# A change to a kernel

A Trainium2 kernel in raw Bass. Each change is traced through the code before it is run; then its result is given, and at the end why.

## The inputs

From the reference program:

~~~python
kernel_name = 'mk_gps_d1_gnn_r8_cc8d86'
~~~

The reference program's inputs, by name, type and shape:

~~~text
x: float32 [1250, 512]
src: int32 [41250]
dst: int32 [41250]
L0_gnn_lin_W: float32 [512, 512]
L0_gnn_lin_b: float32 [512]
L0_gnn_lin_a: float32 [512]
L0_gnn_conv_W1: float32 [2, 512, 512]
L0_gnn_conv_b1: float32 [2, 512]
L0_gnn_conv_a: float32 [2]
L0_gnn_conv_W2: float32 [2, 512, 512]
L0_gnn_conv_b2: float32 [2, 512]
L0_gnn_bn_gamma: float32 [2, 512]
L0_gnn_bn_beta: float32 [2, 512]
L0_mix_w_qkv: float32 [512, 1536]
L0_mix_w_out: float32 [512, 512]
L0_mix_b_out: float32 [512]
L0_mix_ln_scale: float32 [512]
L0_ffn_gfc1_w: float32 [512, 512]
L0_ffn_gfc1_b: float32 [512]
L0_ffn_gfc2_w: float32 [8, 512]
L0_ffn_gfc2_b: float32 [8]
L0_ffn_W1: float32 [256, 512]
L0_ffn_b1: float32 [256]
L0_ffn_W2: float32 [512, 256]
L0_ffn_b2: float32 [512]
L0_ffn_ln_g: float32 [512]
L0_ffn_ln_b: float32 [512]
L0_ffn_tv_W1: float32 [8, 256, 512]
L0_ffn_tv_b1: float32 [8, 256]
L0_ffn_tv_W2: float32 [8, 512, 256]
L0_ffn_tv_b2: float32 [8, 512]
L0_ffn_tv_ln_g: float32 [8, 512]
L0_ffn_tv_ln_b: float32 [8, 512]
~~~

## The kernel

This version passes the check below. Parts that the changes do not touch are left out, as marked.

~~~python
from contextlib import ExitStack
import concourse.bass as bass
from concourse import mybir
F32 = mybir.dt.float32
F16 = mybir.dt.float16
I32 = mybir.dt.int32
ALU = mybir.AluOpType
ACT = mybir.ActivationFunctionType
AX = mybir.AxisListType
N, D, H, F, E, L, EDGES = 1250, 512, 8, 256, 8, 2, 41250
DH = D // H
P = 125
# ... lines 13 to 15 left out
KB = D // 128
FB = F // 128
CH = 2 * P
J = N // CH
# ... lines 20 to 30 left out
OHS = 4 * KB * CH + 5 * D + 96
# ... lines 32 to 36 left out
TURN = {"xn": 0, "mix": HT, "bn": HT + 1, "x2": HT + 1 + 3 * L, "out": 2 * HT + 1 + 3 * L}
BN_PARTS = ((0, 2), (2, 3), (3, 4))
S_X, S_W, S_H, S_K, S_Q, S_M = 16.0, 256.0, 1 / 16, 256.0, 1024.0, 256.0
S_XW = 1 / (S_X * S_W)
COL = {}
for _name, _n in (("lin_b", 4), ("lin_a", 4), ("b1", 8), ("b2", 8), ("gamma", 8), ("beta", 8), ("conv_a", 2),
                  ("gfc1_b", 4), ("ffn_b1", 2), ("tv_b1", 16), ("gfc2_b", 8), ("gfc2_bc", 1)):
    COL[_name] = (sum(n for _, n in COL.values()), _n)
NCOL = sum(n for _, n in COL.values())
# ... lines 46 to 53 stand in the diff
Q_FIRST, KN_LAG = 7, 2
QV = [("q", _t) for _t in range(Q_FIRST)]
for _t in range(T):
    QV += [("v", _t)] + ([("q", Q_FIRST + _t)] if Q_FIRST + _t < T else [])
assert len(QV) == 2 * T and 2 * (Q_FIRST - KN_LAG) == T
USES = {
    "z": [("qv", 2 * T, "dve", 0), ("ctx", 2, "dve", 1), ("m", KB, "dve", 1)],
    "n": [("mix", T, "dve", 0), ("ffn2", T, "dve", 0)],
    "t": [("lin", 20, "act", 0), ("k", 20, "dve", 0), ("agg0", 20, "act", 0), ("down0", 20, "act", 0),
# ... lines 63 to 69 left out
def before(family, phase, who=None, high=False):
    total = 0
    for name, uses, by, hi in USES[family]:
        if name == phase:
            return total
        if (who is None or by == who) and (hi or not high):
            total += uses
# ... lines 77 to 85 left out
def first_window(phase):
    at = 0
    for name, n in WINDOWS.items():
        if name == phase:
            return at
        at += n
    raise KeyError(phase)
assert sum(WINDOWS.values()) == NWIN and J == HT
# ... lines 94 to 96 left out
def gps_block(nc, dram):
    with ExitStack() as ctx:
        def sb(name, shape, dt=F32):
            return ctx.enter_context(nc.sbuf_tensor(name, shape, dt))
        def sem(name):
            return ctx.enter_context(nc.semaphore(name))
        ps = ctx.enter_context(nc.psum_tensor("ps", [128, 8, 512], F32))
        def bank(family, slot):
            if family == "t":
                return ps[:, slot, 0:CH]
            return ps[:, {"z": 0, "n": 0, "x": 4, "y": 6}[family] + slot, :]
        x = sb("x", [P, T, D])
        r1 = sb("r1", [128, T * D])
        r2 = sb("r2", [128, T * D])
        r3 = sb("r3", [128, T * D])
        late = sb("late", [128, 2 * T * D + N * T // 2])
        r4, r5 = late[:, 0:T * D], late[:, T * D:2 * T * D]
        adj = late[0:P, 2 * T * D:].bitcast(F16).rearrange("p (h d) -> p h d", h=T)
# ... lines 115 to 129 left out
        mm = r5[:, 0:KB * D].bitcast(F16).rearrange("p (h k n) -> p h k n", h=2, k=KB)
# ... lines 131 to 133 left out
        hid_t = tr16(r2, FB)
        centred = nat32(r1)
        squares = r4[0:P, 0:2 * D].rearrange("p (b c) -> p b c", b=2)
        tv = late[:, 0:2 * E * KB * F].rearrange("p (w e n) -> p w e n", w=2, e=E)
        stage = sb("stage", [128, KB * D])
        wm32 = stage[:, :].rearrange("p (w n) -> p w n", w=2)
        wslot = sb("wslot", [128, SLOTS, 2, KB, D], F16)
        wm16 = wslot[:, 2].rearrange("p h k n -> p (h k n)").rearrange("p (w h n) -> p w h n", w=2, h=2)
        w1m = wm16[:, 0].rearrange("p h (k f) -> p h k f", k=KB)
        w2m = wm16[:, 1].rearrange("p h (k c) -> p h k c", k=FB)
        assert WEIGHTS.index("gate") % SLOTS == 0
        ohs = sb("ohs", [128, OHS], F16)
        oh_s = ohs[0:P, 0:2 * OH_S].rearrange("p (b c s) -> p b c s", b=2, c=WC)
        oh_d = ohs[0:P, 2 * OH_S:2 * (OH_S + OH_D)].rearrange("p (b c n) -> p b c n", b=2, c=WC)
# ... lines 148 to 155 stand in the diff
        lo_b = ohs[0:P, OHS - (T - LO_TILES) * N:].rearrange("p (h d) -> p h d", h=T - LO_TILES)
        ident = sb("ident", [128, 128])
        cols = sb("cols", [128, NCOL])
        rows = sb("rows", [P, 2, D])
        keys = sb("keys", [P, KEYS])
        sources = sb("sources", [P, KEYS, RUN], F16)
        heads = sb("heads", [P, KEYS])
        iota_mem = sb("iota", [P, 2 * D], F16)
        iota_d = iota_mem[:, 0:SPAN].rearrange("p (d h) -> p d h", h=T)
# ... lines 165 to 197 left out
        g_part, g_terms = stat[:, 64:64 + E], stat[:, 80:80 + E * KB].rearrange("p (e k) -> p e k", e=E)
        gcol = sb("gcol", [128, E])
        grow = heads[0:E, 0:P]
        b1m = sb("b1m", [128, FB])
        gfc2 = sb("gfc2", [128, KB, E])
        prep = late[:, 2 * T * D:]
# ... lines 204 to 210 left out
        lin_neg = prep[:, 3000:3000 + KB * CH].rearrange("p (m n) -> p m n", m=KB)
# ... lines 212 to 216 left out
        got_tvrow, got_wm, got_tv, got_ln = sem("got_tvrow"), sem("got_wm"), sem("got_tv"), sem("got_ln")
# ... lines 218 to 238 left out
        g_ready, g_col, g_vec, diag_ready, b1_done, b2_sum, b2_added, b2_split, b2_ready = sems(
            "g_ready", "g_col", "g_vec", "diag_ready", "b1_done", "b2_sum", "b2_added", "b2_split", "b2_ready")
        merged, pe_merged, wm_high, wm_split = sems("merged", "pe_merged", "wm_high", "wm_split")
# ... lines 242 to 272 left out
        def load_x(queue, pair):
            for lo, hi in ((0, P16), (P16, P)):
                queue.dma_start(x[lo:hi, 2 * pair:2 * pair + 2, :], dram["x"][lo:hi, 2 * pair:2 * pair + 2, :]).then_inc(got_x[pair], 16)
        block = ctx.enter_context(nc.Block())
        @block.sync
        def _(sp):
            load_x(sp, 0)
            sp.dma_start(stage[:, :], dram["w_lin"]).then_inc(got_w, 16)
            load_x(sp, 1)
            load_x(sp, 2)
            sp.dma_start(cols[:, :], dram["cols"]).then_inc(got_cols, 16)
            load_x(sp, 3)
            load_x(sp, 4)
            for lo, hi in ((0, P16), (P16, P)):
                sp.dma_start(ints[lo:hi], dram["edges"][lo:hi]).then_inc(got_edges, 16)
                sp.dma_start(heads_i[lo:hi], dram["heads"][lo:hi]).then_inc(got_edges, 16)
            sp.dma_start(gfc2[:, :, :], dram["gfc2"]).then_inc(got_tvrow, 16)
            for i, name in enumerate(WEIGHTS[1:], 1):
                if i == 1:
                    sp.wait_ge(lin_low, KB)
                else:
                    sp.wait_ge(w_split, i - 1)
                sp.dma_start(stage[:, :], dram["w_" + name]).then_inc(got_w, 16)
                if i == 1:
                    for lo, hi in ((0, P16), (P16, P)):
                        sp.dma_start(rows[lo:hi, 0:2, :], dram["mix_rows"][lo:hi]).then_inc(got_rows, 16)
            sp.wait_ge(mixed, T)
            sp.dma_start(rows[:, :, :], dram["ln_rows"][:, 0:2]).then_inc(got_ln, 16)
            sp.wait_ge(adj_ready, 1)
            sp.dma_start(b2_row, dram["ln_rows"][:, 2]).then_inc(got_ln, 16)
            sp.wait_ge(tmp_free, KB + KB * J * L)
            sp.dma_start(tvrow, dram["tv_rows"]).then_inc(got_tvrow, 16)
# ... lines 305 to 312 stand in the diff
                for lo, hi in ((0, P16), (P16, P)):
                    sp.dma_start(dram["out"][lo:hi, t, :], x2_nat[lo:hi, t, :]).then_inc(stored, 16)
            sp.wait_ge(stored, 32 * T)
        @block.tensor
        def _(pe):
            for f in USES:
                pe.sem_inc(free[f, "act"], RING[f])
                pe.sem_inc(free[f, "dve"], RING[f])
# ... lines 321 to 324 left out
            def window(phase, i):
# ... lines 326 to 328 left out
                _, at = nc.values_load_multi_w_load_instructions(
# ... lines 330 to 332 left out
                nc.tensor.matmul(ps[:, 6 + slot, 0:WK], zeros[:, :], iota_mem[:, 0:WK], start=True, stop=False)
                pe.wait_ge(oh_ready, w + 1)
                for c in range(WC):
                    mm_ = nc.tensor.matmul(ps[:, 6 + slot, bass.ds(at[c], SPAN)], oh_s[:, slot, c, :], oh_d[:, slot, c, :],
# ... lines 337 to 355 left out
            def down(layer):
                w = weight(f"down{layer}")
                with pe.Fori(0, BY_CHUNK) as j:
                    pe.wait_ge(tmp_free, KB + KB * J * layer + KB * j + KB)
                    product_chunk(f"down{layer}", w, a_t, j, bass.ts(j, CH))
                if layer:
                    pe.wait_ge(got_tvrow, 32)
                    for r in range(2):
                        wait_bank(pe, "x", "rows", r, r)
                        nc.tensor.matmul(bank("x", r)[0:P, :], ones[0:E, 0:P], tvrow[:, r, :], start=True, stop=True
                                         ).then_inc(full["x"], 1)
                for i, (m, j) in enumerate(DOWN):
                    if i >= ENDS:
                        pe.wait_ge(tmp_free, KB + KB * J * layer + KB * j + KB)
                        product(f"down{layer}", i, i % KB, w, m, a_t, slice(j * CH, (j + 1) * CH))
# ... lines 371 to 392 left out
            def flip_tile_to_t(family, phase, src, t):
                wait_bank(pe, family, phase, t, t % 2)
                for m in range(KB):
                    mm_ = nc.tensor.transpose(bank(family, t % 2)[:, m * P:(m + 1) * P],
                                              src[:, t, m * 128:(m + 1) * 128], ident[0:P, 0:P])
                mm_.then_inc(full[family], 1)
            def flip_tile_to_nat(family, phase, src, t, ready=None):
                wait_bank(pe, family, phase, t, t % 2)
                for m in range(KB):
                    if ready:
                        ready(m)
                    mm_ = nc.tensor.transpose(bank(family, t % 2)[0:P, m * 128:(m + 1) * 128],
                                              src[:, m, t * P:(t + 1) * P], ident[:, :])
# ... lines 406 to 470 left out
            for t in range(T):
# ... lines 472 to 480 left out
                if t == T - 4:
                    pe.wait_ge(chk_ready, 1)
                    nc.tensor.matmul(ps[0:1, 6, 0:2], ones[0:P, 0:1], chk[:, 0:2], start=True, stop=True).then_inc(chk_sum, 1)
# ... lines 484 to 491 left out
            def gather(layer, general):
# ... lines 493 to 500 left out
                if layer:
                    chunk_sums(0, slice(0, CH), [T - 1])
                with pe.Fori(layer, J) as j:
                    chunk_sums(j, bass.ts(j, CH), range(T))
            def layers(general):
                for layer in range(L):
# ... lines 507 to 509 left out
                    else:
                        wait_weight(pe, "up1")
                        for t in range(T + 2):
                            if t < T:
                                up_tile(1, t)
                            if t >= 2:
                                wait_done(pe, "x", "up1", t - 1)
                                for m in range(KB if t < T + 1 else 0):
                                    if t == 2:
                                        wait_bank(pe, "t", "agg1", m, m)
                                    add_tiles(1, m, [t - 2], lambda h: adj[:, h], slice(0, CH), start=True)
# ... lines 521 to 523 left out
            with pe.If(is_rare):
                with pe.Fori(0, NWIN) as w:
                    pe.wait_ge(g_low, w + 1)
                    nc.tensor.matmul(ps[0:P, 6, 0:WK], general[:, 2, 0:P], general[:, 2, P:], start=True, stop=False)
                    with pe.Fori(0, COLS // 2) as c:
                        pe.wait_ge(g_oh, w * (COLS // 2) + c + 2)
                        for b in range(2):
                            mm_ = nc.tensor.matmul(ps[0:P, 6, 0:WK], general[:, b, 0:P], general[:, b, P:],
                                                   start=False, stop=False)
                        mm_.then_inc(g_used, 1)
                    nc.tensor.matmul(ps[0:P, 6, 0:WK], general[:, 2, 0:P], general[:, 2, P:], start=False, stop=True
# ... lines 535 to 551 left out
            for g in range(HT):
                wait_done(pe, "x", "x2", 2 * g + 2)
                for m in range(KB):
                    product("gate", KB * g + m, m, weight("gate"), m, x2_t, slice(g * CH, (g + 1) * CH))
                    if m == 1 and g + 1 < HT:
                        flip_x2(g + 1)
                if g + 3 < HT:
                    flip_gnn(g + 3)
            pe.wait_ge(g_ready, 1)
            wait_bank(pe, "x", "g", 0, 0)
# ... lines 562 to 589 stand in the diff
            pe.wait_ge(b2_ready, 2)
            natural("ffn2", hid_t, w2m, blocks=FB, ready=lambda i: pe.wait_ge(tmp_free, KB + 2 * KB * J + J + i + 1),
# ... lines 592 to 598 stand in the diff
            def scale_weight(name):
                i = WEIGHTS.index(name)
                act.wait_ge(got_w, 16 * (i + 1))
                nc.scalar.activation(stage[:, :], stage[:, :], ACT.Copy, scale=S_W).then_inc(w_scaled, 1)
            def high_weight(name, scale=1.0):
                i = WEIGHTS.index(name)
                if scale == 1.0:
                    act.wait_ge(w_scaled, i - 1)
                else:
                    act.wait_ge(got_w, 16 * (i + 1))
                wait_slot(act, i)
                nc.scalar.activation(wslot[:, i % SLOTS, 0].rearrange("p k n -> p (k n)"), stage[:, :], ACT.Copy, scale=scale
# ... lines 611 to 614 left out
            def window(phase, i):
                w = first_window(phase) + i
                act.wait_ge(adj_full, w + 3)
                nc.scalar.activation(adj[:, :, w * WIN:(w + 1) * WIN], ps[0:P, 6 + w % 2, 0:WK].rearrange("p (d h) -> p h d", h=T),
                                     ACT.Copy, accum_out=adj_sum[:, w:w + 1]).then_inc(adj_freed, 1)
            def deviations(lo, hi, turn, rows_=P, scaled=0):
                act.wait_ge(var_ready, turn + 1)
                nc.scalar.activation(std[0:rows_, lo:hi], mv[0:rows_, lo:hi, 1], ACT.Sqrt,
                                     bias=eps[0:rows_, scaled:scaled + 1], scale=S_X ** -2 if scaled == 1 else 1.0
                                     ).then_inc(std_ready, 1)
            def high_tile_nat(family, phase, dst, scale, t, slot):
                wait_full(act, family, phase, t)
                nc.scalar.activation(dst[:, 0, t, :], bank(family, slot)[0:P, :], ACT.Copy, scale=scale
                                     ).then_inc(high[family], 1)
            def normalize(dst, src, t):
                nc.scalar.activation(dst[:, t, :], src[:, t, :], ACT.Identity, bias=shift[0:P, t:t + 1],
                                     scale=rstd[0:P, t:t + 1]).then_inc(ln_done, 1)
            def high_tile_t(phase, dst, t, scale=1.0):
                wait_full(act, "x", phase, t)
                nc.scalar.activation(dst[:, 0, :, t * P:(t + 1) * P],
                                     bank("x", t % 2)[:, 0:KB * P].rearrange("p (k n) -> p k n", k=KB), ACT.Copy,
                                     scale=scale).then_inc(high["x"], 1)
            def high_lin(m):
                act.wait_ge(got_w, 16)
                nc.scalar.activation(quarter(wslot[:, 0, 0].rearrange("p k n -> p (k n)"), m), quarter(stage[:, :], m), ACT.Copy,
                                     scale=S_W).then_inc(lin_high, 1)
            def lin_blocks(j, blocks):
                chunk = slice(j * CH, (j + 1) * CH)
                for m in blocks:
# ... lines 644 to 646 left out
                    nc.scalar.activation(lin_neg[:, m, :], bank("t", m), ACT.Relu, bias=lin_minus[:, m:m + 1], scale=-1 / S_W)
                    nc.scalar.activation(lin_t[:, m, chunk], bank("t", m), ACT.Relu, bias=lin_bias[:, m:m + 1], scale=1 / S_W
                                         ).then_inc(free["t", "act"], 1)
            def high_in(j, blocks):
                chunk = slice(j * CH, (j + 1) * CH)
                for m in blocks:
                    act.wait_ge(lin_out, KB * j + m + 1)
                    nc.scalar.activation(in_t[:, 0, m, chunk], lin_t[:, m, chunk], ACT.Copy).then_inc(in_high, 1)
# ... lines 655 to 699 left out
            for m in range(KB):
                nc.scalar.activation(k_t[:, m, :], k_t[:, m, :], ACT.Exp, bias=kneg[:, m:m + 1],
                                     accum_out=ksum[:, m:m + 1]).then_inc(k_exp, 1)
            for i, (kind, t) in enumerate(QV):
                if kind == "q":
# ... lines 705 to 708 left out
                    nc.scalar.activation(q_nat[:, t, :], q_nat[:, t, :], ACT.Exp, scale=S_XW).then_inc(q_exp, 1)
# ... lines 710 to 713 left out
                else:
                    wait_full(act, "z", "qv", i)
                    nc.scalar.activation(v_nat[:, 0, t, :], bank("z", i % 4)[0:P, :], ACT.Copy, scale=1 / S_W).then_inc(v_high, 1)
# ... lines 717 to 730 left out
            for p in range(KB):
                wait_full(act, "z", "m", p)
                nc.scalar.activation(mm[:, 0, p, :], bank("z", p), ACT.Identity, scale=krec[:, p:p + 1]).then_inc(high["z"], 1)
# ... lines 734 to 746 left out
            with act.If(is_rare):
                with act.Fori(0, NWIN) as w:
                    act.wait_ge(g_full, w + 1)
                    nc.scalar.activation(adj[:, :, bass.ts(w, WIN)], ps[0:P, 6, 0:WK].rearrange("p (d h) -> p h d", h=T),
                                         ACT.Copy).then_inc(g_high, 1)
            nc.scalar.preload_act_table(ACT.Sqrt)
            act.wait_ge(bias_ready, 1)
            def product_out(layer, j, m):
                wait_full(act, "t", f"agg{layer}", KB * j + m)
                act.wait_ge(tmp_free, KB * (J * layer + j) + m + 1)
                nc.scalar.activation(act_tmp[:, m, :], bank("t", m), ACT.Identity, bias=bias_a[:, KB * layer + m:KB * layer + m + 1],
                                     scale=S_H / S_X).then_inc(free["t", "act"], 1)
            def top(layer, j, m):
                act.wait_ge(prelu_out, KB * (J * layer + j) + m + 1)
                nc.scalar.activation(a_t[:, 0, m, j * CH:(j + 1) * CH], act_tmp[:, m, :], ACT.Copy).then_inc(hid_high, 1)
# ... lines 762 to 767 left out
            def hidden(i):
# ... lines 769 to 771 left out
                for out in (hid_t[:, 0, m, j * CH:(j + 1) * CH], act_tmp[:, i % KB, :]):
                    last = nc.scalar.activation(out, bank("t", i % KB), ACT.Relu, bias=b1m[:, m:m + 1], scale=1 / S_W)
                last.then_inc(free["t", "act"], 1)
            def scaled_chunk(g, lo=0, hi=KB):
                chunk = slice(g * CH, (g + 1) * CH)
                for m in range(lo, hi):
                    nc.scalar.activation(gnn_t[:, m, chunk], gnn_t[:, m, chunk], ACT.Identity, bias=bn_shift[:, m:m + 1],
                                         scale=bn_scale[:, m:m + 1]).then_inc(layer_out, 1)
            def high_in1(j, lo=0, hi=KB):
                chunk = slice(j * CH, (j + 1) * CH)
                for m in range(lo, hi):
                    nc.scalar.activation(in_t[:, 0, m, chunk], gnn_t[:, m, chunk], ACT.Relu, bias=bn_shift[:, m:m + 1],
                                         scale=bn_scale[:, m:m + 1]).then_inc(in_high, 1)
            for layer in range(L):
# ... lines 786 to 793 left out
                def down_out(lo, hi):
                    for i in range(lo, hi):
                        m, j = DOWN[i]
                        wait_full(act, "t", f"down{layer}", i)
                        nc.scalar.activation(gnn_t[:, m, j * CH:(j + 1) * CH], bank("t", i % KB), ACT.Identity,
                                             bias=col("b2", KB * layer + m), scale=1 / (S_W * S_H)).then_inc(free["t", "act"], 1)
# ... lines 800 to 838 left out
            def gate_out(g, lo, hi):
                for m in range(lo, hi):
                    wait_full(act, "t", "gate", KB * g + m)
                    nc.scalar.activation(bank("t", m), bank("t", m), ACT.Relu, bias=col("gfc1_b", m), scale=S_XW,
                                         accum_out=gsum[:, m, g:g + 1]).then_inc(free["t", "act"], 1)
# ... lines 844 to 853 left out
            high_x2(0)
            scaled_chunk(3)
            for g in range(HT):
                if g + 1 < HT:
                    normalize_x2(g + 1)
                gate_out(g, 0, 2)
                if g + 1 < HT:
                    high_x2(g + 1)
# ... lines 862 to 871 stand in the diff
                nc.scalar.activation(w1m[:, 0, :, columns], wm32[:, 0, :].rearrange("p (k f) -> p k f", k=KB)[:, :, columns],
                                     ACT.Copy, scale=S_W).then_inc(wm_high, 1)
            def high_w2(h):
                act.wait_ge(merged, merged_at(FB + h))
                part = slice(h * D, (h + 1) * D)
# ... lines 877 to 888 stand in the diff
                        act.wait_ge(centre_done, t + 1)
                        act.wait_ge(norm_ready, TURN["out"] + u + 1)
                        nc.scalar.activation(centred[:, t, :], centred[:, t, :], ACT.Copy, scale=rstd[0:P, t:t + 1]
                                             ).then_inc(ln_done, 1)
            for u, tiles in enumerate(UNITS):
                act.wait_ge(minus_ready, u + 1)
                for t in tiles:
                    last = nc.scalar.activation(squares[:, t % 2], x2_nat[:, t, :], ACT.Square, bias=row_minus[:, t:t + 1],
                                                accum_out=row_square[:, t:t + 1])
                last.then_inc(squared, 1)
                act.wait_ge(squared, u + 1)
                part = slice(tiles[0], tiles[-1] + 1)
                nc.scalar.activation(std[0:P, part], row_square[:, part], ACT.Sqrt, bias=eps[0:P, 2:3], scale=1 / D
# ... lines 902 to 905 left out
        def _(dve):
            steps = [0]
            def then(ins):
                ins.then_inc(dve_step, 1)
                steps[0] += 1
                dve.wait_ge(dve_step, steps[0])
            column = []
            def first_columns(w):
                _, at = nc.values_load_multi_w_load_instructions(
                    window_at[0:1, w:min(w + AT_ONCE, NWIN)], engines=[mybir.EngineType.DVE], min_val=0, max_val=COLS,
                    skip_runtime_bounds_check_because="a count of at most COLS heads, less one, and not below zero")
                column.extend(at)
            def window(phase, i):
                w = first_window(phase) + i
                slot, at = w % 2, column[w]
                dve.wait_ge(adj_full, w + 1)
                nc.vector.tensor_scalar(base[:, slot], heads[:, bass.ds(at, LOADED)], float(WK * w), float(WK * w + WK - SPAN),
                                        ALU.max, ALU.min).then_inc(base_ready, 1)
                nc.vector.tensor_tensor(oh_s[:, slot].rearrange("p c (s r) -> p c s r", r=RUN),
                                        iota_s.unsqueeze(1).to_broadcast([P, WC, 128 // RUN, RUN]),
                                        sources[:, bass.ds(at, WC), :].unsqueeze(2).to_broadcast([P, WC, 128 // RUN, RUN]),
                                        ALU.is_equal)
                dve.wait_ge(base_ready, w + 1)
                nc.vector.tensor_scalar(offsets[0:1, slot, :], base[0:1, slot], float(-WK * w), None, ALU.add
                                        ).then_inc(off_ready, 1)
                nc.vector.tensor_tensor(rel[:, slot], keys[:, bass.ds(at, WC)].unsqueeze(2).to_broadcast([P, WC, T]),
# ... lines 932 to 939 left out
            def low(out, src, hi, scale=1.0):
                if isinstance(scale, float) and scale == 1.0:
                    return nc.vector.tensor_tensor(out, src, hi, ALU.subtract)
                return nc.vector.scalar_tensor_tensor(out, src, scale, hi, ALU.mult, ALU.subtract)
            def low_tile_nat(family, phase, dst, scale, t, slot):
                wait_high(dve, family, phase, t)
                low(dst[:, 1, t, :], bank(family, slot)[0:P, :], dst[:, 0, t, :], scale).then_inc(free[family, "dve"], 1)
# ... lines 947 to 950 left out
            def normalizer(lo, hi, turn):
                dve.wait_ge(std_ready, turn + 1)
                then(nc.vector.reciprocal(rstd[0:P, lo:hi], std[0:P, lo:hi]))
                nc.vector.scalar_tensor_tensor(shift[0:P, lo:hi], mv[0:P, lo:hi, 0], -1.0, rstd[0:P, lo:hi], ALU.mult,
                                               ALU.mult).then_inc(norm_ready, 1)
            def pair_statistics(src, g):
                for t in (2 * g, 2 * g + 1):
                    last = nc.vector.bn_stats(stat[0:P, 6 * t:6 * t + 6], src[:, t, :])
                then(last)
                aggregate(2 * g, 2 * g + 2)
            def low_tile_t(phase, dst, t, scale=1.0):
                wait_high(dve, "x", phase, t)
                tile = slice(t * P, (t + 1) * P)
                low(dst[:, 1, :, tile], bank("x", t % 2)[:, 0:KB * P].rearrange("p (k n) -> p k n", k=KB), dst[:, 0, :, tile],
                    scale).then_inc(free["x", "dve"], 1)
# ... lines 966 to 978 left out
            def high_lin(m):
                dve.wait_ge(got_w, 16)
                then(nc.vector.tensor_scalar(quarter(wslot[:, 0, 0].rearrange("p k n -> p (k n)"), m), quarter(stage[:, :], m),
# ... lines 982 to 990 left out
            def lin_chunk(j):
                chunk = slice(j * CH, (j + 1) * CH)
                for m in range(KB):
                    wait_done(dve, "t", "lin", KB * j + m + 1)
                    nc.vector.scalar_tensor_tensor(lin_t[:, m, chunk], lin_neg[:, m, :], lin_minus[:, KB + m:KB + m + 1],
                                                   lin_t[:, m, chunk], ALU.mult, ALU.add).then_inc(lin_out, 1)
# ... lines 997 to 1012 left out
            nc.vector.tensor_scalar(lin_bias[:, :], col("lin_b", 0, KB), S_X, None, ALU.mult).then_inc(lin_neg_ready, 1)
# ... lines 1014 to 1039 left out
            nc.vector.tensor_scalar(first[:, 1:2], first[:, 1:2], -1.0, 0.0, ALU.add, ALU.max).then_inc(firsts, 1)
            nc.vector.tensor_scalar(tile_i, ints[:, 0, :], 1 / P, -0.496, ALU.mult, ALU.add).then_inc(dve_step, 1)
# ... lines 1042 to 1045 left out
            nc.vector.scalar_tensor_tensor(src_tile, src_tile, float(P), tile_i, ALU.is_ge, ALU.add).then_inc(dve_step, 1)
# ... lines 1047 to 1054 left out
            nc.vector.tensor_copy(window_at[:, :], ps[0:1, 7, 0:NWIN]).then_inc(window_ready, 1)
# ... lines 1056 to 1066 left out
            for j in range(J):
                for m in range(KB):
# ... lines 1069 to 1072 left out
                    nc.vector.tensor_scalar(k_t[:, m, j * CH:(j + 1) * CH], bank("t", m), S_XW, None, ALU.mult, ALU.max,
                                            accum_out=kmax[:, m, j:j + 1]).then_inc(free["t", "dve"], 1)
            wait_done(dve, "t", "k", 20)
            nc.vector.tensor_reduce(kneg[:, :], kmax[:, :, :], AX.X, ALU.max, negate=True).then_inc(k_max, 1)
# ... lines 1077 to 1127 left out
            for t in range(T):
# ... lines 1129 to 1136 left out
                if t == T - 5:
                    dve.wait_ge(adj_freed, 2 + NWIN)
                    nc.vector.tensor_reduce(chk[:, 0:1], adj_sum[:, :], AX.X, ALU.add)
                    nc.vector.tensor_scalar(stat[0:P, 64:64 + NWIN], adj_sum[:, :], F16_EXACT, None, ALU.is_ge, ALU.add,
                                            accum_out=chk[:, 1:2]).then_inc(chk_ready, 1)
# ... lines 1142 to 1178 left out
            def prelu_pair(layer, j, m):
                at = KB * (J * layer + j)
# ... lines 1181 to 1184 left out
                for q in (m, m + 1):
                    dve.wait_ge(neg_ready, at + q + 1)
                    nc.vector.scalar_tensor_tensor(act_tmp[:, q, :], act_tmp[:, q, :], 0.0, negative[:, q, :], ALU.max, ALU.add
                                                   ).then_inc(prelu_out, 1)
            def low_in1(j, lo=0, hi=KB):
                chunk = slice(j * CH, (j + 1) * CH)
                shifted = (negative, act_tmp)[j % 2]
                for m in range(lo, hi):
                    if j > 1:
                        dve.wait_ge(in_low, KB * (J + j - 2) + m + 1)
                    nc.vector.tensor_scalar(shifted[:, m, :], gnn_t[:, m, chunk], bn_scale[:, m:m + 1], bn_shift[:, m:m + 1],
                                            ALU.mult, ALU.add).then_inc(bn_out, 1)
# ... lines 1197 to 1201 left out
            def scaled_chunk(j, lo, hi):
                chunk = slice(j * CH, (j + 1) * CH)
                for m in range(lo, hi):
                    nc.vector.tensor_scalar(gnn_t[:, m, chunk], gnn_t[:, m, chunk], bn_scale[:, m:m + 1], bn_shift[:, m:m + 1],
                                            ALU.mult, ALU.add).then_inc(first_out, 1)
            def ln_rows():
                dve.wait_ge(got_ln, 32)
                then(nc.vector.tensor_scalar(rows[:, 0:2, :], rows[:, 0:2, :], 1 - LN_MERGE * E, None, ALU.mult))
                for r in range(2):
                    wait_full(dve, "x", "rows", r)
                    nc.vector.scalar_tensor_tensor(rows[:, r, :], bank("x", r)[0:P, :], LN_MERGE, rows[:, r, :], ALU.mult, ALU.add
                                                   ).then_inc(free["x", "dve"], 1)
            for layer in range(L):
                for j in range(J):
# ... lines 1216 to 1220 left out
                    if layer == 0 and j == 1:
                        then(last)
# ... lines 1223 to 1226 left out
                with dve.Fori(0, BY_CHUNK) as j:
                    for m in range(KB):
                        wait_done(dve, "t", f"down{layer}", KB * j + m + 1)
                        ins = nc.vector.bn_stats(bn_stat[:, m, bass.ts(j, 6)], gnn_t[:, m, bass.ts(j, CH)])
# ... lines 1231 to 1235 left out
                def spread(part):
                    lo, hi = BN_PARTS[part]
                    for i, (m, j) in enumerate(DOWN):
                        if i >= ENDS and lo <= m < hi:
                            wait_done(dve, "t", f"down{layer}", i + 1)
                            ins = nc.vector.bn_stats(bn_stat[:, m, 6 * j:6 * j + 6], gnn_t[:, m, j * CH:(j + 1) * CH])
                    then(ins)
# ... lines 1243 to 1245 left out
                def scales(part):
                    lo, hi = BN_PARTS[part]
                    dve.wait_ge(std_ready, turn + part + 1)
                    scale, shift_ = bn_scale[:, lo:hi], bn_shift[:, lo:hi]
                    then(nc.vector.reciprocal(scale, std[:, lo:hi]))
                    then(nc.vector.tensor_tensor(scale, scale, col("gamma", KB * layer + lo, hi - lo), ALU.mult))
                    then(nc.vector.tensor_tensor(shift_, mv[:, lo:hi, 0], scale, ALU.mult))
# ... lines 1253 to 1274 left out
            def add_gnn(g):
                for t in (2 * g, 2 * g + 1):
                    wait_full(dve, "y", "gnn", t)
                    nc.vector.scalar_tensor_tensor(x[:, t, :], bank("y", t % 2)[0:P, :], 0.0, x[:, t, :], ALU.max, ALU.add
# ... lines 1279 to 1285 left out
                dve.wait_ge(dve_step, steps[0])
                aggregate(2 * g, 2 * g + 2)
                normalizer(2 * g, 2 * g + 2, TURN["x2"] + g)
            add_gnn(0)
            normalizer_of(0)
            for g in range(HT):
                if g + 1 < HT:
                    add_gnn(g + 1)
                for t in (2 * g, 2 * g + 1):
# ... lines 1295 to 1300 stand in the diff
                                                gmean[:, :].unsqueeze(2).to_broadcast([128, KB, E]), ALU.mult, ALU.mult))
            nc.vector.tensor_reduce(g_part[:, :], g_terms[:, :, :], AX.X, ALU.add).then_inc(g_ready, 1)
# ... lines 1303 to 1333 stand in the diff
            add_pe_part(w1_part(wm32[:, 0, :], 0), ps[:, 6, :].rearrange("p (k f) -> p k f", k=KB), 1)
            scratch = stat[:, 0:FB * E].rearrange("p (f e) -> p f e", f=FB)
            then(nc.vector.tensor_tensor(scratch, col("tv_b1", 0, FB * E).rearrange("p (f e) -> p f e", f=FB),
                                         gcol[:, :].unsqueeze(1).to_broadcast([128, FB, E]), ALU.mult))
            then(nc.vector.tensor_reduce(b1m[:, :], scratch, AX.X, ALU.add))
# ... lines 1339 to 1361 stand in the diff
            def residual(u):
                for t in UNITS[u]:
                    wait_full(dve, "n", "ffn2", t)
                    nc.vector.scalar_tensor_tensor(x2_nat[:, t, :], bank("n", t % 2)[0:P, :], S_XW * S_X, x2_nat[:, t, :],
                                                   ALU.mult, ALU.add, accum_out=row_sum[:, t:t + 1]).then_inc(free["n", "dve"], 1)
                wait_done(dve, "n", "ffn2", UNITS[u][-1] + 1)
                part = slice(UNITS[u][0], UNITS[u][-1] + 1)
                nc.vector.tensor_scalar(row_minus[:, part], row_sum[:, part], -1 / D, None, ALU.mult).then_inc(minus_ready, 1)
            def centre(u):
                dve.wait_ge(minus_ready, u + 1)
                for t in UNITS[u]:
                    nc.vector.scalar_tensor_tensor(centred[:, t, :], x2_nat[:, t, :], row_minus[:, t:t + 1], rows[:, 0, :],
                                                   ALU.add, ALU.mult).then_inc(centre_done, 1)
            def finish_unit(u):
                dve.wait_ge(std_ready, TURN["out"] + u + 1)
                part = slice(UNITS[u][0], UNITS[u][-1] + 1)
# ... lines 1378 to 1380 left out
                for t in UNITS[u]:
                    if not pool_adds(t):
                        nc.vector.scalar_tensor_tensor(x2_nat[:, t, :], centred[:, t, :], rstd[0:P, t:t + 1], x[:, t, :],
                                                       ALU.mult, ALU.add).then_inc(out_dve, 1)
# ... lines 1385 to 1392 left out
        def _(pool):
            steps = [0]
            def then(ins):
                ins.then_inc(pool_step, 1)
                steps[0] += 1
                pool.wait_ge(pool_step, steps[0])
# ... lines 1399 to 1402 left out
            then(nc.gpsimd.memset(ident[:, :], 0.0))
            nc.gpsimd.affine_select(out=ident[:, :], in_=ident[:, :], compare_op=ALU.not_equal, fill=1.0, base=0,
# ... lines 1405 to 1412 left out
            def normalize(g):
                pool.wait_ge(norm_ready, TURN["xn"] + g + 1)
                for t in (2 * g, 2 * g + 1):
                    nc.gpsimd.tensor_scalar(xn_nat[:, t, :], x[:, t, :], mv[0:P, t, 0:1], rstd[0:P, t:t + 1], ALU.subtract, ALU.mult
                                            ).then_inc(ln_done, 1)
            def split_weight(name):
                i = WEIGHTS.index(name)
                pool.wait_ge(w_high, i)
                for k in range(KB):
                    last = nc.gpsimd.tensor_tensor(wslot[:, i % SLOTS, 1, k, :], stage[:, k * D:(k + 1) * D],
# ... lines 1423 to 1427 left out
            for j in range(J):
                for m in range(KB):
                    chunk = slice(j * CH, (j + 1) * CH)
# ... lines 1431 to 1435 left out
            with pool.Fori(0, T) as t_:
                pool.wait_ge(q_rec, t_ + 1)
                tile = q_nat[:, bass.ds(t_, 1), :].rearrange("p o (h d) -> p (o h) d", h=H)
                nc.gpsimd.tensor_tensor(tile, tile, qsum[:, bass.ds(t_, 1), :].rearrange("p o h -> p (o h)").unsqueeze(2)
                                        .to_broadcast([P, H, DH]), ALU.mult).then_inc(q_soft, 1)
            for name in ("down0", "up1", "down1"):
                split_weight(name)
            def low_prelu(layer, j):
                chunk = slice(j * CH, (j + 1) * CH)
# ... lines 1445 to 1448 left out
            def mix_tile(t):
                pool.wait_ge(ln_done, T + t + 1)
                then(nc.gpsimd.tensor_tensor(mix_nat[:, t, :], mix_nat[:, t, :], rows[:, 1, :], ALU.mult))
                nc.gpsimd.tensor_tensor(x[:, t, :], x[:, t, :], mix_nat[:, t, :], ALU.add).then_inc(mixed, 1)
# ... lines 1453 to 1464 left out
            nc.gpsimd.memset(b2_pair, 0.0)
            wait_done(pool, "x", "rows", 2)
            for t in range(T):
                pool.wait_ge(ln_done, 2 * T + t + 1)
                nc.gpsimd.tensor_tensor(x[:, t, :], x[:, t, :], rows[:, 1, :], ALU.add).then_inc(xb_ready, 1)
            def low_hidden(i):
                m, j = divmod(i, J)
                chunk = slice(j * CH, (j + 1) * CH)
# ... lines 1473 to 1479 stand in the diff
                                    ).then_inc(b2_split, 1)
            pool.wait_ge(b2_split, 1)
            nc.gpsimd.tensor_copy(b2_high, b2_row[0:2 * LOW_ROW, :]).then_inc(b2_split, 1)
            pool.wait_ge(b2_split, 2)
            nc.gpsimd.tensor_copy(b2_pair[0:1, :], b2_high[0:1, :]).then_inc(b2_ready, 1)
# ... lines 1485 to 1491 stand in the diff
                pool.wait_ge(ln_done, 3 * T + k + 1)
                nc.gpsimd.tensor_tensor(x2_nat[:, t, :], centred[:, t, :], x[:, t, :], ALU.add).then_inc(out_pool, 1)
def kernel(**inputs):
    import numpy as np
    import concourse.bacc as bacc
    from concourse.bass_utils import run_bass_kernel_spmd
    def arr(name):
        return np.asarray(inputs[name])
    def blocks(w):
        return np.ascontiguousarray(w.reshape(-1, 128, w.shape[-1]).transpose(1, 0, 2).reshape(128, -1))
    def columns(v):
        return v.reshape(-1, 128).T
    def spread(v, n):
        return np.broadcast_to(v, (n,) + v.shape)
# ... lines 1506 to 1510 left out
    gfc2_col[:E, 0] = gfc2_b
    weights = {
        "lin": arr(g + "lin_W").T, "q": qkv[:, 0:D], "k": qkv[:, D:2 * D], "v": qkv[:, 2 * D:], "out": arr(m + "w_out"),
# ... lines 1514 to 1517 left out
    arrays["x"] = np.ascontiguousarray(arr("x").reshape(T, P, D).transpose(1, 0, 2))
    arrays["edges"] = np.ascontiguousarray(np.stack([src.T, dst.T], 1))
    arrays["heads"] = np.ascontiguousarray(spread(dst[:, 0], NW))
    arrays["cols"] = np.ascontiguousarray(np.concatenate([
# ... lines 1522 to 1524 left out
        arr(f + "tv_b1").reshape(E, FB, 128).transpose(2, 1, 0).reshape(128, FB * E), spread(gfc2_b, 128), gfc2_col], 1))
# ... lines 1526 to 1528 left out
    arrays["gfc2"] = blocks(arr(f + "gfc2_w").T).reshape(128, KB, E)
    arrays["w_ffn"] = np.concatenate([blocks(arr(f + "W1").T), blocks(arr(f + "W2").T)], 1)
    arrays["tv"] = np.ascontiguousarray(np.stack(
        [np.stack([blocks(w.T) for w in arr(f + n)], 1) for n in ("tv_W1", "tv_W2")], 1))
    nc = bacc.Bacc("TRN2", target_bir_lowering=False, num_devices=1)
    dram = {n: nc.dram_tensor("in_" + n, a.shape, mybir.dt.from_np(a.dtype), kind="ExternalInput").ap()
            for n, a in arrays.items()}
    dram["out"] = nc.dram_tensor("out_0", (P, T, D), F32, kind="ExternalOutput").ap()
    gps_block(nc, dram)
    result = run_bass_kernel_spmd(nc, [{"in_" + n: a for n, a in arrays.items()}], core_ids=[0])
    return np.ascontiguousarray(result.results[0]["out_0"].transpose(1, 0, 2)).reshape(N, D)
~~~

## The check

Each version is built for the chip and then run in the instruction-level simulator with its race detector on. The run must end, and the outputs must be finite and agree with the reference within bounds. A version can fail by a data race, a semaphore race, a deadlock, NaN or inf, wrong values, a read of memory that it has not written, or a refusal by the build. The simulator fills memory that was never written with NaN and refuses most reads of bytes that still belong to an earlier tile.

## Change 1, to the kernel above

~~~diff
--- before.py
+++ after.py
@@ -46,8 +46,9 @@
 WEIGHTS = ["lin", "up0", "k", "q", "v", "out", "down0", "up1", "down1", "gate"]
 SLOTS = 3
 AT_ONCE = 5
-PE_EXPERTS = 4
-PE_SHARE = (4, 3, 4, 3)
+GROUP = 32
+GROUPS = 128 // GROUP
+SETS = E // GROUPS
 S_B, LOW_ROW = 64.0, 32
 WINDOWS = {"up0": 4, "k": 6, "v": 10, "mix": 5}
 UP_LAG, FIRSTS_AT, K_EVERY = 6, 2, 3
@@ -148,8 +149,12 @@
         act_tmp = ohs[:, 0:2 * KB * CH].bitcast(F32).rearrange("p (m n) -> p m n", m=KB)
         negative = ohs[:, 2 * KB * CH:4 * KB * CH].bitcast(F32).rearrange("p (m n) -> p m n", m=KB)
         tvrow = ohs[0:E, 2 * KB * CH:2 * KB * CH + 6 * D].bitcast(F32).rearrange("e (r c) -> e r c", r=3)
-        g_diag = ohs[:, 2 * KB * CH + 6 * D:2 * KB * CH + 6 * D + PE_EXPERTS * 256].bitcast(F32).rearrange(
-            "p (e n) -> p e n", e=PE_EXPERTS)
+        gate_at = 2 * KB * CH + 6 * D
+        def gate_tile(at, n):
+            return ohs[:, gate_at + at:gate_at + at + 2 * n].bitcast(F32)
+        g_stack = gate_tile(0, SETS * GROUP).rearrange("p (s i) -> p s i", s=SETS)
+        of_group, in_group = gate_tile(128, GROUP), gate_tile(192, GROUPS)
+        g_own, g_picked = gate_tile(208, SETS), gate_tile(224, E).rearrange("p (s e) -> p s e", s=SETS)
         b2_ones = ohs[:, OHS - 128:OHS]
         general = ohs[0:P, 0:3 * (P + WK)].rearrange("p (b n) -> p b n", b=3)
         lo_a = r1[0:P, 0:LO_TILES * N // 2].bitcast(F16).rearrange("p (h d) -> p h d", h=LO_TILES)
@@ -305,8 +310,11 @@
             sp.wait_ge(w_split, len(WEIGHTS) - 1)
             sp.dma_start(stage[:, :], dram["w_ffn"]).then_inc(got_wm, 16)
             sp.wait_ge(full["t"], before("t", "gate"))
+            grouped = dram["tv"].rearrange("(j i) w e n -> i w j e n", j=GROUPS)
             for w in range(2):
-                sp.dma_start(tv[:, w], dram["tv"][:, w]).then_inc(got_tv, 16)
+                for e in range(E):
+                    own, at = slice(e % GROUPS * GROUP, (e % GROUPS + 1) * GROUP), e // GROUPS * GROUPS
+                    sp.dma_start(tv[own, w, at:at + GROUPS, :], grouped[:, w, :, e, :]).then_inc(got_tv, 16)
             for t in range(T):
                 adder = out_pool if pool_adds(t) else out_dve
                 sp.wait_ge(adder, sum(pool_adds(u) == pool_adds(t) for u in range(t + 1)))
@@ -562,28 +570,29 @@
             nc.tensor.matmul(bank("x", 0)[:, 0:E], ones[:, :], g_part[:, :], start=True, stop=True).then_inc(full["x"], 1)
             wait_bank(pe, "x", "g", 1, 1)
             nc.tensor.matmul(bank("x", 1)[0:E, 0:P], g_part[:, :], ones[:, 0:P], start=True, stop=True).then_inc(full["x"], 1)
-            def merge_on_pe(bank_, part, share):
-                for k in range(PE_EXPERTS - share, PE_EXPERTS):
-                    pe.wait_ge(diag_ready, k + 1)
-                    last = nc.tensor.matmul(bank_, g_diag[:, k, :], part(E - PE_EXPERTS + k), start=(k == PE_EXPERTS - share),
-                                            stop=(k == PE_EXPERTS - 1))
+            def merge_on_pe(bank_, part):
+                for set_ in range(SETS):
+                    pe.wait_ge(diag_ready, set_ + 1)
+                    for j in range(GROUPS):
+                        last = nc.tensor.matmul(bank_[j * GROUP:(j + 1) * GROUP], g_stack[:, set_, :], part(GROUPS * set_ + j),
+                                                start=(set_ == 0), stop=(set_ == SETS - 1))
                 last.then_inc(pe_merged, 1)
             def merge_w1(bank_, m):
                 merge_on_pe(ps[:, bank_, :].rearrange("p (k f) -> p k f", k=KB),
-                            lambda e: tv[:, 0, e, :].rearrange("p (k f) -> p k f", k=KB)[:, :, m * 128:(m + 1) * 128], PE_SHARE[m])
+                            lambda e: tv[:, 0, e, :].rearrange("p (k f) -> p k f", k=KB)[:, :, m * 128:(m + 1) * 128])
             def merge_w2(bank_, h):
-                merge_on_pe(ps[:, bank_, :], lambda e: tv[:, 1, e, h * D:(h + 1) * D], PE_SHARE[FB + h])
-            pe.wait_ge(got_tv, 32)
+                merge_on_pe(ps[:, bank_, :], lambda e: tv[:, 1, e, h * D:(h + 1) * D])
+            pe.wait_ge(got_tv, 32 * E)
             wait_done(pe, "y", "gnn", T)
             merge_w1(6, 0)
-            pe.wait_ge(g_vec, 1)
-            nc.tensor.matmul(ps[0:P, 7, :], grow[:, :], tvrow[:, 2, :], start=True, stop=True).then_inc(b2_sum, 1)
             merge_w1(5, 1)
             for m in range(FB):
                 pe.wait_ge(wm_split, m + 1)
                 for j in range(J):
                     product("ffn1", J * m + j, (J * m + j) % 4, w1m, m, x2_t, slice(j * CH, (j + 1) * CH))
                 if m == 0:
+                    pe.wait_ge(g_vec, 1)
+                    nc.tensor.matmul(ps[0:P, 7, :], grow[:, :], tvrow[:, 2, :], start=True, stop=True).then_inc(b2_sum, 1)
                     merge_w2(4, 0)
                     merge_w2(6, 1)
             pe.wait_ge(wm_split, FB + 2)
@@ -592,7 +601,7 @@
                     bias=lambda c: nc.tensor.matmul(bank("n", c)[0:P, :], b2_ones[:, 0:P], b2_pair[:, :],
                                                     start=True, stop=False))
         def merged_at(part):
-            return sum(2 * (E - n) + 1 for n in PE_SHARE[:part + 1])
+            return part + 1
         @block.scalar
         def _(act):
             nc.scalar.preload_act_table(ACT.Sqrt)
@@ -862,10 +871,6 @@
                 gate_out(g, 2, KB)
                 if g == 0:
                     scaled_chunk(4)
-            act.wait_ge(g_col, 1)
-            for k in range(PE_EXPERTS):
-                e = E - PE_EXPERTS + k
-                nc.scalar.activation(g_diag[:, k, :], ident[:, :], ACT.Copy, scale=gcol[:, e:e + 1]).then_inc(diag_ready, 1)
             def high_w1(part):
                 act.wait_ge(merged, merged_at(part))
                 columns = slice(part * 128, (part + 1) * 128)
@@ -877,12 +882,12 @@
                 nc.scalar.activation(wm16[:, 1, 0, part], wm32[:, 1, part], ACT.Copy, scale=S_W).then_inc(wm_high, 1)
             high_w1(0)
             act.wait_ge(b1_done, 1)
+            high_w1(1)
             for i in range(FB * J):
                 hidden(i)
-                if i == 1:
-                    high_w1(1)
-                if i in (J - 1, 2 * J - 2):
-                    high_w2(int(i > J))
+                if i == J - 1:
+                    high_w2(0)
+                    high_w2(1)
             def scale_unit(u):
                 for t in UNITS[u]:
                     if pool_adds(t):
@@ -1295,6 +1300,8 @@
                     low_tile_t("x2", x2_t, t)
                 if g + 1 < HT:
                     normalizer_of(g + 1)
+            then(nc.vector.tensor_reduce(of_group[:, :], ident[:, :].rearrange("p (e i) -> p i e", e=GROUPS), AX.X, ALU.add))
+            then(nc.vector.tensor_reduce(in_group[:, :], ident[:, :].rearrange("p (e i) -> p e i", e=GROUPS), AX.X, ALU.add))
             wait_done(dve, "t", "gate", 20)
             then(nc.vector.tensor_reduce(gmean[:, :], gsum[:, :, :], AX.X, ALU.add))
             then(nc.vector.scalar_tensor_tensor(g_terms[:, :, :].rearrange("p e k -> p k e"), gfc2[:, :, :], 1 / N,
@@ -1303,31 +1310,24 @@
             wait_full(dve, "x", "g", 0)
             nc.vector.tensor_tensor(gcol[:, :], bank("x", 0)[:, 0:E], col("gfc2_b", 0, E), ALU.add).then_inc(g_col, 1)
             dve.wait_ge(g_col, 1)
+            for set_ in range(SETS):
+                last = nc.vector.scalar_tensor_tensor(g_picked[:, set_, :], gcol[:, GROUPS * set_:GROUPS * (set_ + 1)], 1.0,
+                                                      in_group[:, :], ALU.mult, ALU.mult, accum_out=g_own[:, set_:set_ + 1])
+            then(last)
+            for set_ in range(SETS):
+                nc.vector.tensor_scalar(g_stack[:, set_, :], of_group[:, :], g_own[:, set_:set_ + 1], None, ALU.mult
+                                        ).then_inc(diag_ready, 1)
             dve.wait_ge(got_wm, 16)
-            dve.wait_ge(got_tv, 32)
-            half_done = [0]
-            def merge(total, task, experts):
-                halves = [(total[:, k:k + n], lambda e, k=k, n=n: task(e)[:, k:k + n])
-                          for n in [total.shape[1] // 2] for k in (0, n)]
-                for e in range(experts):
-                    for h, (out, part) in enumerate(halves):
-                        if e:
-                            dve.wait_ge(merged, half_done[0] + 2 * e + h - 1)
-                        nc.vector.scalar_tensor_tensor(out, part(e), gcol[:, e:e + 1], out, ALU.mult, ALU.add).then_inc(merged, 1)
-                half_done[0] += 2 * experts
-                dve.wait_ge(merged, half_done[0])
             def add_pe_part(total, bank_, n):
                 dve.wait_ge(pe_merged, n)
                 nc.vector.tensor_tensor(total, bank_, total, ALU.add).then_inc(merged, 1)
-                half_done[0] += 1
-                dve.wait_ge(merged, half_done[0])
+                dve.wait_ge(merged, n)
             def w1_part(ap, part):
                 return ap.rearrange("p (k f) -> p k f", k=KB)[:, :, part * 128:(part + 1) * 128]
             def low_w1(part):
                 dve.wait_ge(wm_high, part + 1)
                 low(w1m[:, 1, :, part * 128:(part + 1) * 128], w1_part(wm32[:, 0, :], part),
                     w1m[:, 0, :, part * 128:(part + 1) * 128], S_W).then_inc(wm_split, 1)
-            merge(w1_part(wm32[:, 0, :], 0), lambda e: w1_part(tv[:, 0, e, :], 0), E - PE_SHARE[0])
             wait_full(dve, "x", "g", 1)
             nc.vector.tensor_scalar(grow[:, :], bank("x", 1)[0:E, 0:P], cols[0:E, COL["gfc2_bc"][0]:COL["gfc2_bc"][0] + 1], None,
                                     ALU.add).then_inc(g_vec, 1)
@@ -1339,23 +1339,17 @@
             low_w1(0)
             then(nc.vector.tensor_tensor(b1m[:, :], b1m[:, :], col("ffn_b1", 0, FB), ALU.add))
             nc.vector.tensor_scalar(b1m[:, :], b1m[:, :], S_X, None, ALU.mult).then_inc(b1_done, 1)
-            merge(w1_part(wm32[:, 0, :], 1), lambda e: w1_part(tv[:, 0, e, :], 1), E - PE_SHARE[1])
             add_pe_part(w1_part(wm32[:, 0, :], 1), ps[:, 5, :].rearrange("p (k f) -> p k f", k=KB), 2)
+            low_w1(1)
             dve.wait_ge(b2_sum, 1)
             nc.vector.tensor_tensor(b2_row[0:2 * LOW_ROW, :], ps[0:2 * LOW_ROW, 7, :], b2_row[0:2 * LOW_ROW, :], ALU.add
                                     ).then_inc(b2_added, 1)
-            low_w1(1)
             def half(h):
                 return slice(h * D, (h + 1) * D)
-            def merge_w2(h):
-                merge(wm32[:, 1, half(h)].rearrange("p (k n) -> p k n", k=2),
-                      lambda e: tv[:, 1, e, half(h)].rearrange("p (k n) -> p k n", k=2), E - PE_SHARE[FB + h])
             def low_w2(h):
                 dve.wait_ge(wm_high, FB + h + 1)
                 low(wm16[:, 1, 1, half(h)], wm32[:, 1, half(h)], wm16[:, 1, 0, half(h)], S_W).then_inc(wm_split, 1)
-            merge_w2(0)
             add_pe_part(wm32[:, 1, half(0)], ps[:, 4, :], FB + 1)
-            merge_w2(1)
             low_w2(0)
             add_pe_part(wm32[:, 1, half(1)], ps[:, 6, :], FB + 2)
             low_w2(1)
@@ -1473,7 +1467,7 @@
                 wait_done(pool, "t", "ffn1", i + 1)
                 nc.gpsimd.tensor_tensor(hid_t[:, 1, m, chunk], act_tmp[:, i % KB, :], hid_t[:, 0, m, chunk], ALU.subtract
                                         ).then_inc(tmp_free, 1)
-            for i in range(2):
+            for i in range(J):
                 low_hidden(i)
             pool.wait_ge(b2_added, 1)
             nc.gpsimd.tensor_scalar(b2_row[0:2 * LOW_ROW, :], b2_row[0:2 * LOW_ROW, :], S_B, 1.0, ALU.mult, ALU.mult
@@ -1485,7 +1479,7 @@
             nc.gpsimd.tensor_tensor(b2_pair[LOW_ROW:LOW_ROW + 1, :], b2_row[LOW_ROW:LOW_ROW + 1, :],
                                     b2_high[LOW_ROW:LOW_ROW + 1, :], ALU.subtract).then_inc(b2_ready, 1)
             pool.wait_ge(b2_ready, 2)
-            for i in range(2, FB * J):
+            for i in range(J, FB * J):
                 low_hidden(i)
             pool.wait_ge(xb_ready, T)
             for k, t in enumerate(u for u in range(T) if pool_adds(u)):
~~~

### Trace

1. The hunks, in order.
 - Constants: `PE_EXPERTS`, `PE_SHARE` go; `GROUP`=32, `GROUPS`=4, `SETS`=2 (E=8) arrive.
 - `ohs`: `g_diag` is replaced by `g_stack`, `of_group`, `in_group`, `g_own`, `g_picked`.
 - sync: 2 `tv` DMAs become 16, regrouped by expert; semaphore `got_tv`.
 - tensor: `merge_on_pe` uses quadrant outputs; banks 6, 5, 4, 6; the `g_vec` wait and the bank 7 matmul move behind the first ffn1 block.
 - `merged_at` becomes `part + 1`.
 - scalar: `g_diag` writes go; `high_w1(1)` and `high_w2` move.
 - vector: group masks, `g_own`, `g_stack`; all `merge` loops go; `low_w1(1)` moves before `b2_sum`.
 - gpsimd: `low_hidden` splits at J=5 instead of 2.

2. Space in `ohs`. `gate_at` = 2·4·250 + 6·512 = 5072. `g_stack` takes 5072–5200, `of_group` 5200–5264, `in_group` 5264–5272, `g_own` 5280–5284, `g_picked` 5296–5312. OHS = 4000+2560+96 = 6656, so `b2_ones` begins at 6528, and `tvrow` ends at 5072. The new tiles are disjoint. The old `g_diag` reached 6096, so nothing grows.

3. Are the masks, now written earlier than `g_diag` was, laid over live `lo_b` bytes? The vector engine writes them after `add_gnn`, which did `wait_full(dve, "y", "gnn", t)` up to the last tile. Those transposes follow the gather matmuls on the tensor queue, and the Trainium skill's tensor page states that matmuls complete in program order. The gather reads are finished.

4. Loads. For e=0: `own`=0:32, `at`=0; partition i, slot j receives row 32j+i of expert 0. For e=5: `own`=32:64, `at`=4; slots 4..7. For e=7: 96:128, slots 4..7. Every partition and all eight slots are covered for both w. The source is [32,4,1024] and so is the destination, with partitions only in dim 0. Count: 16 DMAs × 16 = 256 = `32 * E`, the full total. The DMA gate on `full["t"]` is unchanged.

5. Arithmetic. `of_group[p,i]` sums `ident` over groups: 1 where p%32 = i. `in_group[p,j]` is 1 where p//32 = j. `g_own[p,s]` is meant as the sum over j of gcol[4s+j]·in_group[p,j] = g[4s+p//32]. The accumulator with a final `ALU.mult` is taken as a sum; the `row_sum` use has a final add and does not distinguish this, and the Trainium skill does not say. `g_stack[p,s,i]` is that gate where p%32 = i. The matmul for (s,j) gives output row 32j+i = the sum of g[4s+e']·W[4s+e'][32j+i]; s=0 and s=1 together cover 8 experts. The values are right under that reading.

6. Accumulation. For each bank the order is s=0: quadrants 0,1,2,3 with `start`, then s=1: quadrants 0..3 with `stop`. Four groups are open in one bank. The Trainium skill's PSUM page says groups in different quadrants of one bank are independent, since `first_mm` clears only bank × written quadrants. Outputs start at partitions 0, 32, 64 and 96 and hold 512 fp32, one bank. This place holds.

7. Vector dependencies. `then(last)` covers both `g_own` columns on the FIFO engine before `g_stack` reads them. `diag_ready` rises to 1, then 2; the tensor engine waits for `set_ + 1`. `merged` is now raised only by `add_pe_part`: 1, 2, 3, 4, matching `merged_at(0)`=1, `merged_at(1)`=2, `merged_at(2)`=3, `merged_at(3)`=4.

8. Deadlock? Scalar does `high_w1(0)` (merged 1), `b1_done`, `high_w1(1)` (merged 2), then `hidden(0..4)`. Vector reaches merged 2 with no need of the hidden tiles, then waits `b2_sum`. Tensor issues `b2_sum` after ffn1 chunks 0..4, which need only `hidden(0)`; it and gpsimd `low_hidden(0..4)` are both ahead of any `b2` wait on those engines. Then `b2_added`, add 3, `high_w2(0)`, `low_w2(0)`, add 4, `high_w2(1)`. No cycle appears.

9. Banks 4, 6 and 7. `merge_w2(4,0)` and `merge_w2(6,1)` follow `pe.wait_ge(wm_split, 1)`. `low_w1(0)` comes after the vector reads of bank 4 (`gcol`) and bank 6 (`add_pe_part(..., 1)`). Bank 7 is written after `wait_done(pe, "y", "gnn", T)`. These are ordered.

10. Bank 5. `bank("x", 1)` is `ps[:, 5, :]`. The tensor engine puts the row gates there: `nc.tensor.matmul(bank("x", 1)[0:E, 0:P], g_part[:, :], ones[:, 0:P], ...)`. The vector engine reads them in `nc.vector.tensor_scalar(grow[:, :], bank("x", 1)[0:E, 0:P], ...).then_inc(g_vec, 1)`. Then `merge_w1(5, 1)` overwrites bank 5, columns 0..511, partitions 0..31 first. Does the read finish before that write? Formerly `pe.wait_ge(g_vec, 1)` stood between `merge_w1(6, 0)` and `merge_w1(5, 1)`. That wait now sits under `if m == 0:` after the first five ffn1 products.

11. Remaining waits ahead of `merge_w1(5, 1)`: `got_tv` 256, `wait_done(pe, "y", "gnn", T)`, and `diag_ready` 1 and 2. `diag_ready` 2 comes from the second `g_stack` write. On the vector queue that precedes `dve.wait_ge(got_wm, 16)`, `wait_full(dve, "x", "g", 1)` and the `grow` read. So no increment after the read is waited on. `wait_bank(pe, "x", "g", 1, 1)` guards only the earlier g write. The tensor lines from `merge_w1(6, 0)` to `merge_w1(5, 1)` are printed contiguously, so no hidden wait intervenes.

12. Concretely, with `diag_ready`=2 the tensor engine may run the 8 matmuls into bank 6 and then the `start` matmul into bank 5 quadrant 0, while the vector engine may still be reading partitions 0..7 of that quadrant. Usually the short vector read would win over 8 matmuls of 512 columns, leaving the values right, yet nothing orders the pair. The PSUM page also names such a meeting in one bank × quadrant a collision.

13. Weighing. Layout, counts, quadrant accumulation and progress close; the accumulator's operator is a residual doubt about values. The unordered vector read of bank 5 against `merge_w1(5, 1)` is present on every schedule as a missing ordering, and it is met before any output is compared. The forecast is a data race on PSUM bank 5.

Verdict before the run: it fails with a data race (chance of passing: 6 in 100).

### Result

The version failed with a data race.

~~~text
PsumBankConflict: PSUM bank conflict (core 0): PE WRITE(ps) and the earlier DVE READ(ps) both use PSUM bank 5, partitions 0-31, and nothing orders them: the earlier instruction is DVE instruction #636 and engine PE is only synchronized with DVE instructions through #635.
Prior Instruction I-11017 : DVE TensorScalarPtr wait:S[x_full]>=64 out=[dt.float32@heads_set:[[346, 8], [1, 125]]] in=[dt.float32@ps_set+2560:[[4096, 8], [1, 125]], dt.float32@cols_set+72:[[73, 8], [1, 1]]] op0=AluOpType.add reverse0=False op1=AluOpType.bypass reverse1=False apply_transpose=False is_tensor_scalar_addr=False is_scalar_tensor_tensor=False is_tensor_tensor_scan=False negate_second_output=False  update:S[g_vec]++1
Current Instruction I-8126 :  PE Matmult wait:S[diag_ready]>=1 out=[dt.float32@ps_set+2560:[[4096, 32], [1, 512]]] in=[dt.float32@late_set+128:[[16490, 128], [256, 4], [1, 128]], dt.float32@ohs_set+2536:[[3328, 128], [1, 32]]] start_tensor_calc=True stop_tensor_calc=False tile_size=(128, 32) tile_position=(0, 0) 
~~~

## Trying a fix

Steps 10 and 11 found this fault. DVE #636 is the `grow` read of PSUM bank 5, and its `g_vec` increment is awaited only after `merge_w1(5, 1)`; PE knows DVE through #635. The wait must precede that merge.

~~~diff
--- before.py
+++ after.py
@@ -586,4 +586,5 @@
             wait_done(pe, "y", "gnn", T)
             merge_w1(6, 0)
+            pe.wait_ge(g_vec, 1)
             merge_w1(5, 1)
             for m in range(FB):
~~~

The new wait puts the `grow` read before every write of bank 5. It cannot close a cycle: the vector engine raises `g_vec` before its first `add_pe_part`, needing only `got_wm` and the earlier gate matmul. The later bank 7 matmul keeps its own wait, now already met. No count or space changes. The main risk is a fault hidden so far, chiefly whether `accum_out` behind `ALU.mult` sums the picked gates, as step 5 doubts. Chance of passing: 79 in 100.

The patched version passed the check.

The run confirms that the awaited `g_vec` removes the reported conflict, with no deadlock and values within bounds; the patched version was not run on a chip. The patch cures the fault and keeps the regrouped merges. It gives up starting `merge_w1(5, 1)` before the `grow` read is complete. The forecast's "before every write of bank 5" is too wide: the gate matmul writes that bank before the read.

## Why change 1 failed

The deciding rule, from the Trainium skill's PSUM page and the message, is that two engines on one bank and quadrant must be ordered. In the passing kernel the `g_vec` wait ahead of `merge_w1(5, 1)` gave that order, although it was written for the bank 7 matmul. The fault is real on a chip: by that page an overlap raises a collision and the read mostly returns wrong data, and a late read would find gates already overwritten.

The trace in hindsight. Steps 10 to 12 decided it, and they hold. Two points rested on assumption: step 5 took the accumulator after a final `ALU.mult` as a sum, and step 12 guessed that the read would usually win. The patched version keeps the `g_own` lines, so its pass supports the sum in the simulator; the timing guess was not tested. The quadrant accumulation of step 6 and the absence of a cycle in step 8 also survive in the patched version, again only in the simulator.

To carry over. When a wait is moved down a queue together with the instruction that needed it, check each instruction it used to precede, and for a PSUM bank being reused, whether a remaining wait is signalled after the last read or write by another engine in the quadrants that are reused.
